# A change to a kernel

A Trainium2 kernel in raw Bass. Each change is traced through the code before it is run; then its result is given, and at the end why.

## The inputs

From the reference program:

~~~python
kernel_name = 'mk_seq_preln_d1_jaxref_r4_4bebd8'
~~~

The reference program's inputs, by name, type and shape:

~~~text
L0_attn_x: float32 [4, 2048, 256]
L0_attn_Wq: float32 [256, 128]
L0_attn_bq: float32 [128]
L0_attn_Wk: float32 [256, 128]
L0_attn_bk: float32 [128]
L0_attn_Wv: float32 [256, 128]
L0_attn_bv: float32 [128]
L0_attn_Wa: float32 [256, 1]
L0_attn_ba: float32 [1]
L0_attn_Wb: float32 [256, 1]
L0_attn_bb: float32 [1]
L0_attn_Wg: float32 [256, 128]
L0_attn_bg: float32 [128]
L0_attn_Wo: float32 [128, 256]
L0_attn_bo: float32 [256]
L0_ffn_gamma_x: float32 [256]
L0_ffn_gamma_slot: float32 [256]
L0_ffn_slot_embeds: float32 [8, 128, 256]
L0_ffn_w1: float32 [256, 1024]
L0_ffn_w2: float32 [1024, 256]
~~~

## The kernel

This version passes the check below. Parts that the changes do not touch are left out, as marked.

~~~python
import math
from contextlib import ExitStack
import concourse.bass as bass
import numpy as np
from concourse import mybir
F32 = mybir.dt.float32
F16 = mybir.dt.float16
ALU = mybir.AluOpType
ACT = mybir.ActivationFunctionType
AX = mybir.AxisListType
P = 128
B = 4
T = 2048
D = 256
C = 128
KD = D // P
# ... lines 17 to 21 left out
E_SLOTS = 1024
HID = 4 * D
NS = E_SLOTS // P
NT = T // P
HS = E_SLOTS // 2
QS = HS // P
NF = HID // P
XW = D + 1
# ... lines 30 to 36 left out
NLV = len(LEVELS)
# ... lines 38 to 44 left out
C_ID, C_BLOCK, C_MASK = 0, P, 2 * P
# ... lines 46 to 55 left out
def attention(nc, block, sem, early, io, x1_dram, X_dram, M_dram, ident_m, ident16, seT, w1s, w2s, XT0, L, cmax, rmax):
    lg_ps, L_ok, cm_ok, rm_ok = early
    with ExitStack() as ctx:
        def sb(name, shape, dt=F32):
            return ctx.enter_context(nc.sbuf_tensor(name, shape, dt))
        def two(name, shape, dt=F32):
            return [sb(f"{name}_{q}_", shape, dt) for q in range(2)]
        taken = [0, 0]
        def room_of_L(z, words):
            flat = L[:, z].rearrange("p t n -> p (t n)")
            at = taken[z]
# ... lines 67 to 70 left out
        ident = const[:, C_ID:C_ID + P]
# ... lines 72 to 137 left out
        slots_g = room_of_L(1, NS * D).rearrange("p (e d) -> p e d", e=NS)
        sp_h, sp_l = [room_of_L(1, NS * D // 2).bitcast(F16).rearrange("p (e d) -> p e d", e=NS) for n in range(2)]
# ... lines 140 to 147 left out
        w1_g = slots_g[:, :, :].rearrange("p e d -> p (e d)").rearrange("p (k n) -> p k n", k=KD)
# ... lines 149 to 151 left out
        def side(ap, l, right):
            return ap.rearrange("p (m two h) -> p m two h", two=2, h=1 << l)[:, :, right, :]
# ... lines 154 to 157 left out
        consts_in, cols_in, pool_consts, dve_consts = (
            sem("consts_in"), sem("cols_in"), sem("pool_consts"), sem("dve_consts"))
        x_in = [sem(f"x_in{q}") for q in range(2)]
        (stats_ok, mv_ok, rstd_a, rstd_ok, shift_ok, xn_ok, xnT_ps, xhT_ok, xlT_ok, kv_ps, kv_ok, kn_ok,
         krn_a, krn_ok, kh_ok, ab_ok, q_ps, q_ok, gate_ps, gate_ok, alpha_ps, db_ok, gam_ok, gbc_ok, kT_ps, kT_ok,
         kk_ps, M_ok, kTg_ok, qTg_ok, khd_ok, moff_ok, xres_ok) = map(sem, (
             "stats_ok mv_ok rstd_a rstd_ok shift_ok xn_ok xnT_ps xhT_ok xlT_ok kv_ps kv_ok kn_ok "
             "krn_a krn_ok kh_ok ab_ok q_ps q_ok gate_ps gate_ok alpha_ps db_ok gam_ok gbc_ok kT_ps kT_ok "
             "kk_ps M_ok kTg_ok qTg_ok khd_ok moff_ok xres_ok").split())
# ... lines 167 to 180 stand in the diff
            for i in range(-4, 0):
                step(i, i % 2)
            with eng.Fori(0, looped) as j:
# ... lines 184 to 191 left out
        def value(eng, v):
            return v if isinstance(v, int) else eng.snap(eng.to_reg(v))
# ... lines 194 to 198 left out
        def _(sp):
# ... lines 200 to 215 left out
            def store_x1(c):
                sp.wait_ge(x1_ok, c + 2)
                sp.dma_start(x1_dram[:, bass.ds(c * P, P), :].rearrange("b p d -> p b d"), x1[:, :, :])\
                    .then_inc(x1_out, 16)
            def store_high(c):
                n = value(sp, c + 1)
                sp.wait_ge(consts_in, N_CONSTS)
                sp.wait_ge(Xh_ok, n)
                sp.dma_start(X_dram[0, :, bass.ds(c * P, P), :].rearrange("b p d -> p b d"), Xh[:, :, :])\
                    .then_inc(X_out, 16)
            def store_low(c):
                n = value(sp, c + 2)
                sp.wait_ge(consts_in, N_CONSTS)
                sp.wait_ge(Xl_ok, n)
                sp.dma_start(X_dram[1, :, bass.ds(c * P, P), :].rearrange("b p d -> p b d"), Xl[:, :, :])\
                    .then_inc(X_out, 16)
            def load_XT0(first, past):
                sp.wait_ge(X_out, 32 * past + 32)
                if first > 0:
                    sp.wait_ge(XT0_in, 32 * XT0_PARTS.index(first) + 32)
                for s in range(2):
                    sp.dma_start_transpose(XT0[:, s * KD:(s + 1) * KD, first * P:past * P],
                                           X_dram[s, 0, first * P:past * P, :]).then_inc(XT0_in, 16)
            load_first(0)
            sp.dma_start(const[:, C_ID:C_ID + P], io["const"][:, C_ID:C_ID + P]).then_inc(ident_in, 16)
# ... lines 241 to 255 left out
                (w1_in, io["L0_ffn_w1"].rearrange("(k p) n -> p k n", p=P)),
                (w2_in, io["L0_ffn_w2"].rearrange("(f p) n -> p f n", p=P)),
            ):
# ... lines 259 to 265 stand in the diff
                if live(i):
                    store_high(i)
                if live(i + 1):
# ... lines 269 to 276 left out
        @block.gpsimd
        def _(pool):
# ... lines 279 to 288 left out
            def norm(c):
# ... lines 290 to 294 left out
                pool.tensor_tensor(shift[:, :], pool_zeros[:, :], mv[:, :, 0], ALU.subtract).then_inc(rstd_a, 1)
# ... lines 296 to 299 left out
            def residual(c, q):
                pool.wait_ge(x_in[q], x_arrived(c, q))
                if isinstance(c, int) and c == 0:
                    pool.wait_ge(consts_in, N_CONSTS)
                if later(c, 2):
                    pool.wait_ge(x1_ok, c)
                pool.tensor_tensor(xres[q][:, :, :], x[q][:, :, :], over_batches(bo[:, :], D), ALU.add)\
                    .then_inc(xres_ok, 1)
# ... lines 308 to 330 left out
            def cut(c, q, n):
                pool.wait_ge(M_ok, c + 1)
                at = C_MASK + n * P
# ... lines 334 to 342 left out
            def output_norm(c):
                n = c + 1
                pool.wait_ge(var2_ok, n)
                pool.tensor_tensor(rvar[:, :], var2[:, :], neg_half[:, :], ALU.pow)
                pool.tensor_tensor(shift2[:, :], pool_zeros[:, :], mv2[:, :, 0], ALU.subtract).then_inc(shift2_a, 1)
                pool.wait_ge(shift2_a, n)
                pool.tensor_tensor(shift2[:, :], shift2[:, :], rvar[:, :], ALU.mult).then_inc(shift2_ok, 1)
# ... lines 350 to 377 left out
        def _(dve):
# ... lines 379 to 445 left out
            def column(c, s):
# ... lines 447 to 453 left out
                dve.tensor_tensor(Zc[:, :, s + 1:], old, tmp[:, :, s + 1:], ALU.subtract).then_inc(col_ok, 1)
            def columns_done(c):
# ... lines 456 to 458 left out
                dve.sem_inc(base_ok, 1)
            def doubling(c, q, n):
                dve.wait_ge(Z_ps, NLV * c + n + 1)
                if n < NCUT:
                    l = CUTS[n]
                    Zr = side(Z[q][:, :, :].rearrange("p b t -> p (b t)"), l, 1)
                    dve.tensor_tensor(Zr, Zr, packed(bank[3][:, 0:B * HP], l), ALU.subtract).then_inc(Z_ok, 1)
                else:
                    Zr = Z[q][0:HP, :, HP:]
                    dve.tensor_tensor(Zr, Zr, bank[3][0:HP, 0:B * HP].rearrange("p (b t) -> p b t", b=B),
                                      ALU.subtract).then_inc(Z_ok, 1)
            def right_side(c, q):
                dve.wait_ge(kr_ps, c + 1)
                dve.tensor_tensor(X0[:, :, :], kvab[q][:, :, C:2 * C], by_batch[0], ALU.subtract).then_inc(X0_ok, 1)
# ... lines 473 to 479 left out
            def weights(c, q):
                dve.wait_ge(sc_ps, c + 1)
                dve.tensor_tensor(PT[:, :, :], by_batch[1], gamb[q][:, :, :], ALU.mult).then_inc(PT_ok, 1)
# ... lines 483 to 485 left out
            def residual(c, q):
                dve.wait_ge(xres_ok, c + 1)
                dve.wait_ge(x1_out, 16 * c + 16)
                if later(c, 1):
                    dve.wait_ge(xf_ok, c)
                for h in range(2):
                    hs = slice(2 * h, 2 * h + 2)
                    dve.wait_ge(y_ps, 2 * c + h + 1)
                    last = dve.tensor_tensor(x1[:, hs, :], xres[q][:, hs, :],
                                             bank[h][:, :].rearrange("p (b d) -> p b d", b=2), ALU.add)
                last.then_inc(x1_ok, 1)
            def statistics(c, h):
# ... lines 498 to 503 left out
                if h == 1:
                    last.then_inc(stats2_ok, 1)
            def moments(c):
                n = value(dve, c + 1)
                dve.wait_ge(dve_consts, 1)
                dve.wait_ge(stats2_ok, n)
                for b in range(B):
                    last = dve.bn_aggr(mv2[:, b, :], stats2[:, b, :])
                last.then_inc(mv2_ok, 1)
                dve.wait_ge(mv2_ok, n)
                dve.scalar_tensor_tensor(guard[:, :], mv2[:, :, 1], RMS_GUARD, rms_eps[:, :], ALU.mult, ALU.add)\
                    .then_inc(guard_ok, 1)
            def variance(c):
                dve.wait_ge(guard_ok, c + 1)
                dve.tensor_tensor(var2[:, :], mv2[:, :, 1], guard[:, :], ALU.max).then_inc(var2_ok, 1)
            def low_part(c):
                dve.wait_ge(Xh_ok, c + 1)
                dve.tensor_tensor(Xl[:, :, :], xf[:, :, :], Xh[:, :, :], ALU.subtract).then_inc(Xl_ok, 1)
            def mixture_weights(step):
                if step == 1:
                    dve.wait_ge(mix_in, N_MIX)
                    dve.scalar_tensor_tensor(gxs[:, :], gx[:, :], math.sqrt(D), gs[:, :], ALU.mult, ALU.mult)\
                        .then_inc(gxs_ok, 1)
# ... lines 527 to 544 stand in the diff
                dve.wait_ge(gxs_ok, 1)
# ... lines 546 to 558 stand in the diff
                dve.tensor_copy(ident16[:, :], ident)
                dve.tensor_copy(Zc[:, :, 0:1], over_batches(const[:, C_EYE:C_EYE + 1], 1))
                dve.tensor_copy(ident_m[:, :], ident).then_inc(dve_consts, 1)
                for w, w2 in ((wkv, wkv2), (wqg, wqg2)):
                    dve.tensor_scalar(w2[0][:, :, :], w[:, :, :], WSCALE, None, ALU.mult).then_inc(dve_consts, 1)
                for n, (w, w2) in enumerate(((wkv, wkv2), (wqg, wqg2))):
                    dve.wait_ge(dve_consts, 3 + n)
                    dve.scalar_tensor_tensor(w2[1][:, :, :], w[:, :, :], WSCALE, w2[0][:, :, :],
                                             ALU.mult, ALU.subtract).then_inc(dve_consts, 1)
            def step(i, q):
                r = 1 - q
                at = i if isinstance(i, int) else None
# ... lines 571 to 652 left out
            def early_maxima(t):
                if t == 0:
                    dve.memset(cmax[:, :], -3.0e38).then_inc(cm_ok, 1)
                dve.wait_ge(L_ok[t % 2], t // 2 + 3)
                dve.wait_ge(cm_ok, t + 1)
                dve.tensor_tensor(cmax[:, 0:HS], cmax[:, 0:HS], L[:, 0, t, :], ALU.max).then_inc(cm_ok, 1)
# ... lines 659 to 663 left out
        def _(act):
# ... lines 665 to 779 left out
            def step(i, q):
                r = 1 - q
                at = i if isinstance(i, int) else None
# ... lines 783 to 839 left out
        def _(pe):
# ... lines 841 to 843 left out
            def turn_x(c, h):
# ... lines 845 to 847 left out
                for k in range(KD):
                    for b in range(2):
                        at = (k * 2 + b) * P
# ... lines 851 to 918 left out
            def doubling(c, q, n):
                done = value(pe, NLV * c + n + 1)
                pe.wait_ge(pool_consts, 1)
                pe.wait_ge(P1T_ok, done)
# ... lines 923 to 972 left out
            def outputs(c, last_one):
# ... lines 974 to 976 left out
                for h in range(2):
                    for b in range(2):
                        last = pe.matmul(bank[h][:, b * D:(b + 1) * D], OT[:, 2 * h + b, :], wo[:, :],
# ... lines 980 to 986 stand in the diff
                        pe.wait_ge(seT_ok, e - 2)
                    half16 = bank[5 + e % 3][:, 0:256].bitcast(F16)
                    for s, part in enumerate((sp_h, sp_l)):
                        for k in range(KD):
                            at = (s * KD + k) * P
                            last = pe.transpose(half16[:, at:at + P], part[:, e, k * P:(k + 1) * P], ident16[:, :])
                    last.then_inc(seT_ps, 1)
            def step(i, q):
                r = 1 - q
                at = i if isinstance(i, int) else None
# ... lines 997 to 1058 left out
            def early_logits(t):
                if t == 0:
                    pe.wait_ge(seT_ok, NS)
                    pe.wait_ge(XT0_in, 32)
                if t in XT0_PARTS:
                    pe.wait_ge(XT0_in, 32 * XT0_PARTS.index(t) + 64)
                pe.wait_ge(L_ok[t % 2], t // 2 + 1)
                c = 0
                for k in range(KD):
                    for sx, ss in PARTS3:
                        last = pe.matmul(bank[4 + t % 4][:, :], XT0[:, sx * KD + k, t * P:(t + 1) * P],
                                         seT[:, ss, k, 0:HS], start=(c == 0), stop=(c == 3 * KD - 1))
                        c += 1
                last.then_inc(lg_ps[t % 2], 1)
            steps(pe, step)
# ... lines 1074 to 1080 stand in the diff
        return v if isinstance(v, int) else eng.snap(eng.to_reg(v))
    with ExitStack() as ctx:
        def sb(name, shape, dt=F32):
            return ctx.enter_context(nc.sbuf_tensor("m_" + name, shape, dt))
        def two(name, shape, dt=F32):
            return [sb(f"{name}{p}", shape, dt) for p in range(2)]
        def sem(name):
            return ctx.enter_context(nc.semaphore("m_" + name))
        def sems(name):
            return [sem(f"{name}{p}") for p in range(2)]
        zero = sb("zero", [P, 1])
        X = sb("X", [P, 2, NT, XS], F16)
        table = sb("table", [P, 2])
        rmin = sb("rmin", [P, NT])
        nrm = sb("nrm", [P, NT])
        mcol = sb("mcol", [P, NS])
        Mb = sb("Mb", [P, E_SLOTS])
# ... lines 1098 to 1105 stand in the diff
        sTl = sb("sTl", [P, KD, HS], F16)
        hf = E
        hh = sb("hh", [P, NF, HS], F16)
# ... lines 1109 to 1122 stand in the diff
        acc = [[wide[2 * v + q // 2][:, 512 * (q % 2):512 * (q % 2) + XW] for q in range(QS)] for v in range(2)]
        sT_bank = wide[0]
        up = [wide[1][:, 512 * p:512 * p + HS] for p in range(2)]
        down = [wide[2][:, 512 * p:512 * p + D] for p in range(2)]
        co = [wide[3][:, 512 * p:512 * p + XW] for p in range(2)]
        pc = sem("pool_consts")
        X_in, XT_in, A_dve, cT_ps, mc_ok, Mb_ps, Mb_ok = map(sem, (
            "X_in XT_in A_dve cT_ps mc_ok Mb_ps Mb_ok").split())
# ... lines 1131 to 1140 stand in the diff
                sp.sem_inc(o_out[p], 16)
            def load_XT(b):
                for s in range(2):
                    sp.dma_start_transpose(XT[:, s * KD:(s + 1) * KD, :],
                                           X_dram[s, bass.ds(b, 1), :, :].rearrange("b t d -> (b t) d"))\
                        .then_inc(XT_in, 16)
            def load_X(b):
                sp.wait_ge(pc, 1)
                with sp.Fori(0, NT) as j:
                    for s in range(2):
# ... lines 1151 to 1167 stand in the diff
                sp.wait_ge(cT_ps, 2 * b + 2)
                load_XT(b + 1)
                done = value(sp, (2 * b + 2) * HB + 2)
                sp.wait_ge(pc, 1)
                sp.wait_ge(B_ps[1], done)
# ... lines 1173 to 1175 left out
            for p in range(2):
                sp.wait_ge(o_out[p], 16 * B * HB + 16)
        @block.gpsimd
        def _(pool):
            pool.wait_ge(X_out, 32 * NCH + 32)
            pool.wait_ge(x1_out, 16 * NCH + 16)
# ... lines 1182 to 1185 left out
            pool.memset(Ph[:, :, D:], WSCALE)
            pool.memset(Pl[:, :, D:], 0.0).then_inc(pc, 1)
        @block.vector
        def _(dve):
            for p in range(2):
# ... lines 1191 to 1197 stand in the diff
            def maxima(b, z, g, t):
                nb, tile, half_at = b + 1, 4 * g + t, slice(z * HS, (z + 1) * HS)
                dve.wait_ge(L_ok[t % 2], (2 * b + z) * HB + 2 * g + t // 2 + 3)
                dve.wait_ge(cm_ok, 2 * NT * b + nb + z * NT + tile)
                dve.tensor_tensor(cmax[:, half_at], cmax[:, half_at], L[:, z, bass.ds(tile, 1), :]
                                  .rearrange("q a n -> q (a n)"), ALU.max).then_inc(cm_ok, 1)
                dve.tensor_reduce(rmax[:, bass.ds(z * NT + tile, 1)], L[:, z, bass.ds(tile, 1), :]
                                  .rearrange("q a n -> q (a n)"), AX.X, ALU.max, negate=True)\
                    .then_inc(rm_ok, 1)
            def first_half(b):
                dve.memset(cmax[:, :], -3.0e38).then_inc(cm_ok, 1)
                with dve.Fori(0, NT // 4) as g:
                    for t in range(4):
                        maxima(b, 0, g, t)
            def batch(b):
# ... lines 1213 to 1217 left out
                def shifted(v, g, t):
                    p, s = t % 2, 2 * b + v
                    dve.wait_ge(E_ok[p], s * HB + 2 * g + t // 2 + 1)
                    dve.tensor_tensor(Dm[p][:, :],
                                      L[:, v, bass.ds(4 * g + t, 1), :]
                                      .rearrange("q a n -> q (a n)"),
                                      Mb[:, v * HS:(v + 1) * HS], ALU.subtract).then_inc(D_ok[p], 1)
                def low(v, g, t):
                    p, s = t % 2, 2 * b + v
                    dve.wait_ge(Eh_ok[p], s * HB + 2 * g + t // 2 + 1)
                    dve.tensor_tensor(El[t % 4][:, :], E[t % 4][:, :], Eh[t % 4][:, :], ALU.subtract)\
                        .then_inc(El_ok[p], 1)
                def slots_out(v, qs):
                    s = 2 * b + v
                    dve.wait_ge(B_ps[1], (s + 1) * HB + 2)
# ... lines 1233 to 1241 left out
                def slots_low(v):
                    dve.wait_ge(sTh_ok, 2 * b + v + 1)
                    dve.tensor_tensor(sTl[:, :, :].rearrange("q k n -> q (k n)"), sT_bank[:, :],
                                      sTh[:, :, :].rearrange("q k n -> q (k n)"), ALU.subtract).then_inc(sTl_ok, 1)
# ... lines 1246 to 1250 left out
                def processed_low(v):
                    for q in range(QS):
                        dve.wait_ge(Ph_ok[q % 2], (2 * b + v) * (QS // 2) + q // 2 + 1)
                        dve.tensor_tensor(Pl[:, v * QS + q, 0:D], down[q % 2], Ph[:, v * QS + q, 0:D],
                                          ALU.subtract).then_inc(Pl_ok[q % 2], 1)
# ... lines 1256 to 1270 left out
                for v in range(2):
# ... lines 1272 to 1285 left out
                    for t in range(4 * loops, NT):
# ... lines 1287 to 1291 left out
                        if v == 0 and t == NT - 2:
                            dve.wait_ge(rm_ok, 2 * NT * nb)
                            dve.tensor_tensor(rmin[:, :], rmax[:, 0:NT], rmax[:, NT:], ALU.min).then_inc(rmin_ok, 1)
                        if v == 0 and t == NT - 1:
                            dve.wait_ge(rmin_ok, nb)
# ... lines 1297 to 1330 stand in the diff
            batch(B - 1)
        @block.scalar
        def _(act):
            act.wait_ge(X_out, 32 * NCH + 32)
            act.wait_ge(x1_out, 16 * NCH + 16)
            act.wait_ge(pc, 1)
            for p in range(2):
                act.sem_inc(E_ok[p], 1)
            def logits_out(b, z, g, t):
                n = value(act, (2 * b + z) * HB + 2 * g + t // 2 + 1)
                act.wait_ge(pc, 1)
                act.wait_ge(lg_ps[t % 2], n)
                act.copy(L[:, z, bass.ds(4 * g + t, 1), :].rearrange("q a n -> q (a n)"),
                         lg[t % 4]).then_inc(L_ok[t % 2], 1)
            def first_half(b):
                with act.Fori(0, NT // 4) as g:
                    for t in range(4):
                        logits_out(b, 0, g, t)
            def batch(b):
                nb = value(act, b + 1)
                def maxima_out(z):
                    act.wait_ge(Mb_ps, 2 * b + z + 1)
                    act.copy(Mb[:, z * HS:(z + 1) * HS], Mb_bank[z][:, 0:HS]).then_inc(Mb_ok, 1)
                def exps(v, g, t):
# ... lines 1355 to 1358 left out
                    act.activation(E[t % 4][:, :], Dm[p][:, :], ACT.Exp, bias=eshift[:, 0:1]).then_inc(E_ok[p], 1)
                def high_exps(v, g, t):
# ... lines 1361 to 1364 left out
                    act.copy(Eh[t % 4][:, :], E[t % 4][:, :]).then_inc(Eh_ok[p], 1)
                def slots_high(v):
                    act.wait_ge(sT_ps, 2 * b + v + 1)
                    act.copy(sTh[:, :, :].rearrange("q k n -> q (k n)"), sT_bank[:, :]).then_inc(sTh_ok, 1)
# ... lines 1369 to 1374 left out
                def hidden_high(v):
                    for p in range(2):
                        act.wait_ge(El_ok[p], (2 * b + 2) * HB + 2)
                    hidden(v, 0)
                    for f in range(NF):
                        if f + 1 < NF:
                            hidden(v, f + 1)
                        act.wait_ge(hf_ok[f % 2], (2 * b + v) * (NF // 2) + f // 2 + 1)
                        act.copy(hh[:, f, :], hf[f % 4][:, :]).then_inc(hh_ok[f % 2], 1)
                def processed_high(v):
# ... lines 1385 to 1400 stand in the diff
                maxima_out(0)
                with act.Fori(0, NT // 4 - 2) as g:
                    for t in range(4):
# ... lines 1404 to 1410 left out
                for v in range(2):
# ... lines 1412 to 1421 left out
                    with act.Fori(0, loops) as g:
# ... lines 1423 to 1426 left out
                        if t + 1 < NT:
                            exps(v, 0, t + 1)
                        high_exps(v, 0, t)
# ... lines 1430 to 1448 stand in the diff
            batch(B - 1)
        @block.tensor
        def _(pe):
            pe.wait_ge(pc, 1)
# ... lines 1453 to 1458 stand in the diff
                for k in range(KD):
                    for sx, ss in PARTS3:
                        last = pe.matmul(lg[t % 4], XT[:, sx * KD + k, bass.ds((4 * g + t) * P, P)],
                                         seT[:, ss, k, z * HS:(z + 1) * HS],
# ... lines 1463 to 1465 left out
            def first_half(b):
                pe.wait_ge(XT_in, 32 * b + 32)
                for t in range(4):
                    if t == 2:
                        for p in range(2):
                            pe.wait_ge(o_ok[p], HB * b + 1)
# ... lines 1472 to 1475 left out
            def batch(b):
                nb = value(pe, b + 1)
                def turn_maxima(z):
                    pe.wait_ge(cm_ok, 2 * NT * b + nb + (z + 1) * NT)
                    for e in range(QS):
                        at = z * HS + e * P
# ... lines 1482 to 1489 left out
                for t in range(4):
                    logits(b, 1, 0, t)
                    if t == 1:
                        for p in range(2):
                            pe.wait_ge(Tl_ok[p], HB * b + 1)
# ... lines 1495 to 1499 left out
                def dispatch(v, g, t, first=False):
                    p = t % 2
                    pe.wait_ge(El_ok[p], (2 * b + v) * HB + 2 * g + t // 2 + 3)
# ... lines 1503 to 1519 left out
                def hidden(v):
                    s = 2 * b + v
                    pe.wait_ge(sTl_ok, s + 1)
                    for f in range(NF):
# ... lines 1524 to 1526 left out
                        for k in range(KD):
                            for sw, ss in PARTS3:
                                last = pe.matmul(up[f % 2], w1s[:, sw, k, f * P:(f + 1) * P], sT[ss][:, k, :],
# ... lines 1530 to 1532 left out
                def processed(v):
                    s = 2 * b + v
                    for q in range(QS):
                        pe.wait_ge(Pl_ok[q % 2], s * (QS // 2) + q // 2 + 1)
                        c = 0
                        for f in range(NF):
                            if q == 0:
                                pe.wait_ge(hl_ok[f % 2], s * (NF // 2) + f // 2 + 3)
                            for sh, sw in PARTS3:
                                last = pe.matmul(down[q % 2], hT[sh][:, f, q * P:(q + 1) * P], w2s[:, sw, f, :],
# ... lines 1543 to 1565 stand in the diff
                pe.wait_ge(pc, 1)
                pe.wait_ge(X_in, arrived)
                pe.wait_ge(Mb_ok, 2 * b + 1)
# ... lines 1569 to 1571 left out
                with pe.Fori(0, NT // 4 - 2) as g:
# ... lines 1573 to 1592 left out
                turn(0, 0)
                processed(1)
                turn(0, 1)
                cut_to = value(pe, nb * QS + 1)
# ... lines 1597 to 1608 stand in the diff
            batch(B - 1)
def build(nc, io, out):
    with ExitStack() as ctx:
        x1_dram = nc.dram_tensor("x1_dram", (B, T, D), F32, kind="Internal").ap()
        M_dram = nc.dram_tensor("M_dram", (NBK, BS, B, BS), F32, kind="Internal").ap()
        X_dram = nc.dram_tensor("X_dram", (2, B, T, D), F16, kind="Internal").ap()
        def sb(name, shape, dt=F32):
            return ctx.enter_context(nc.sbuf_tensor(name, shape, dt))
        ident = sb("ident", [P, P])
        ident16 = sb("ident16", [P, P], F16)
        seT = sb("seT", [P, 2, KD, E_SLOTS], F16)
        w1s = sb("w1s", [P, 2, KD, HID], F16)
        w2s = sb("w2s", [P, 2, NF, D], F16)
        XT = sb("XT", [P, 2 * KD, T], F16)
        L = sb("L", [P, 2, NT, HS])
        cmax = sb("cmax", [P, E_SLOTS])
        rmax = sb("rmax", [P, 2 * NT])
        def sem(name):
            return ctx.enter_context(nc.semaphore("a_" + name))
# ... lines 1628 to 1634 stand in the diff
def kernel(**inputs):
    import numpy as _np
    import concourse.bacc as _bacc
# ... lines 1638 to 1649 left out
~~~

## The check

Each version is built for the chip and then run in the instruction-level simulator with its race detector on. The run must end, and the outputs must be finite and agree with the reference within bounds. A version can fail by a data race, a semaphore race, a deadlock, NaN or inf, wrong values, a read of memory that it has not written, or a refusal by the build. The simulator fills memory that was never written with NaN and refuses most reads of bytes that still belong to an earlier tile.

## Change 1, to the kernel above

~~~diff
--- before.py
+++ after.py
@@ -167,14 +167,14 @@
         (M_out, Mrep_in, tmp_ok, col_ok, base_ok, Z0_ok, ZT_ps, ZT_ok, P1T_ps, P1T_ok, Z_ps, Z_ok) = map(sem, (
             "M_out Mrep_in tmp_ok col_ok base_ok Z0_ok ZT_ps ZT_ok P1T_ps P1T_ok Z_ps Z_ok").split())
         (kr_ps, rt_ps, X0_ok, S_ok, U_ps, U_ok, UT_ps, UT_ok, R_ps, R_ok, sc_ps, PT_ok, OT_ps, OT_ok, y_ps, x1_ok,
-         x1_out, stats2_ok, mv2_ok, guard_ok, var2_ok, rvar_ok, shift2_a, shift2_ok, xf_ok, Xh_ok, Xl_ok,
+         x1_out, stats2_ok, mv2_ok, guard_ok, var2_ok, shift2_a, shift2_ok, xf_ok, Xh_ok, Xl_ok,
          X_out) = map(sem, (
              "kr_ps rt_ps X0_ok S_ok U_ps U_ok UT_ps UT_ok R_ps R_ok sc_ps PT_ok OT_ps OT_ok y_ps x1_ok "
-             "x1_out stats2_ok mv2_ok guard_ok var2_ok rvar_ok shift2_a shift2_ok xf_ok Xh_ok Xl_ok X_out").split())
-        (ident_in, XT0_in, mix_in, sq_ok, sn_g, srn_ok, gxs_ok, slg_ok, slh_ok, sll_ok,
-         w1g_ok, w1h_ok, w2h_ok, seT_ps, seT_ok) = map(sem, (
-             "ident_in XT0_in mix_in sq_ok sn_g srn_ok gxs_ok slg_ok slh_ok sll_ok "
-             "w1g_ok w1h_ok w2h_ok seT_ps seT_ok").split())
+             "x1_out stats2_ok mv2_ok guard_ok var2_ok shift2_a shift2_ok xf_ok Xh_ok Xl_ok X_out").split())
+        (ident_in, XT0_in, mix_in, sq_ok, sn_g, srn_ok, gxs_ok, slots_ok,
+         w1_ok, w2h_ok, seT_ps, seT_ok) = map(sem, (
+             "ident_in XT0_in mix_in sq_ok sn_g srn_ok gxs_ok slots_ok "
+             "w1_ok w2h_ok seT_ps seT_ok").split())
         N_CONSTS = 13 * 16
         N_MIX = 6 * 16
         def steps(eng, step, looped=NCH // 2 - 2):
@@ -259,7 +259,7 @@
                 sp.dma_start(dst, src, allow_slow_non_contiguous=True).then_inc(mix_in, 16)
             def step(i, q):
                 if isinstance(i, int) and i == NCH - 2:
-                    sp.wait_ge(sll_ok, 1)
+                    sp.wait_ge(slots_ok, 3)
                     load_XT0(0, XT0_PARTS[0])
                 if isinstance(i, int) and i == NCH - 1:
                     load_XT0(XT0_PARTS[0], XT0_PARTS[1])
@@ -527,18 +527,18 @@
                     for k in range(KD):
                         last = dve.tensor_scalar(w1_g[:, k, :], w1_in[:, k, :], gx_col[:, k:k + 1], WSCALE,
                                                  ALU.mult, ALU.mult)
-                    last.then_inc(w1g_ok, 1)
+                    last.then_inc(w1_ok, 1)
                 elif step == 2:
                     dve.tensor_scalar(w2s[:, 0, :, :], w2_in, WSCALE, None, ALU.mult).then_inc(w2h_ok, 1)
                 elif step == 3:
-                    dve.wait_ge(w1g_ok, 1)
-                    dve.tensor_copy(w1s[:, 0, :, :], w1_g).then_inc(w1h_ok, 1)
+                    dve.wait_ge(w1_ok, 1)
+                    dve.tensor_copy(w1s[:, 0, :, :], w1_g).then_inc(w1_ok, 1)
                 elif step == 4:
                     dve.wait_ge(w2h_ok, 1)
                     dve.scalar_tensor_tensor(w2s[:, 1, :, :], w2_in, WSCALE, w2s[:, 0, :, :],
                                              ALU.mult, ALU.subtract)
                 elif step == 5:
-                    dve.wait_ge(w1h_ok, 1)
+                    dve.wait_ge(w1_ok, 2)
                     dve.tensor_tensor(w1s[:, 1, :, :], w1_g, w1s[:, 0, :, :], ALU.subtract)
             def slots_scaled():
                 dve.wait_ge(srn_ok, 1)
@@ -546,13 +546,13 @@
                 for e in range(NS):
                     last = dve.scalar_tensor_tensor(slots_g[:, e, :], slots_in[:, e, :], srn[:, e:e + 1], gxs[:, :],
                                                     ALU.mult, ALU.mult)
-                last.then_inc(slg_ok, 1)
+                last.then_inc(slots_ok, 1)
             def slots_high():
-                dve.wait_ge(slg_ok, 1)
-                dve.tensor_copy(sp_h[:, :, :], slots_g[:, :, :]).then_inc(slh_ok, 1)
+                dve.wait_ge(slots_ok, 1)
+                dve.tensor_copy(sp_h[:, :, :], slots_g[:, :, :]).then_inc(slots_ok, 1)
             def slots_low():
-                dve.wait_ge(slh_ok, 1)
-                dve.tensor_tensor(sp_l[:, :, :], slots_g[:, :, :], sp_h[:, :, :], ALU.subtract).then_inc(sll_ok, 1)
+                dve.wait_ge(slots_ok, 2)
+                dve.tensor_tensor(sp_l[:, :, :], slots_g[:, :, :], sp_h[:, :, :], ALU.subtract).then_inc(slots_ok, 1)
             def prepare():
                 dve.wait_ge(consts_in, N_CONSTS)
                 dve.wait_ge(ident_in, 16)
@@ -980,7 +980,7 @@
                                          start=True, stop=True)
                     last.then_inc(y_ps, 1)
             def turn_slots(es):
-                pe.wait_ge(sll_ok, 1)
+                pe.wait_ge(slots_ok, 3)
                 pe.wait_ge(dve_consts, 2)
                 for e in es:
                     if e >= 3:
@@ -1074,7 +1074,7 @@
             for t in range(NT):
                 early_logits(t)
         return X_out, x1_out
-def moe(nc, block, early, handed, x1_dram, X_dram, ident, seT, w1s, w2s, XT, L, cmax, rmax, out):
+def moe(nc, block, early, handed, x1_dram, X_dram, ident, ident16, seT, w1s, w2s, XT, L, cmax, rmax, out):
     lg_ps, L_ok, cm_ok, rm_ok = early
     X_out, x1_out = handed
     def value(eng, v):
@@ -1098,8 +1098,10 @@
         eshift = sb("eshift", [P, 1])
         Dm = two("Dm", [P, HS])
         E = [sb(f"E{u}", [P, HS]) for u in range(4)]
-        Eh = [sb(f"Eh{u}", [P, HS], F16) for u in range(4)]
-        El = [sb(f"El{u}", [P, HS], F16) for u in range(4)]
+        Eh_room, El_room = sb("Eh", [P, 4 * HS], F16), sb("El", [P, 4 * HS], F16)
+        Eh = [Eh_room[:, u * HS:(u + 1) * HS] for u in range(4)]
+        El = [El_room[:, u * HS:(u + 1) * HS] for u in range(4)]
+        Wh = [Eh_room[:, 0:E_SLOTS], Eh_room[:, E_SLOTS:], El_room[:, 0:E_SLOTS], El_room[:, E_SLOTS:]]
         rden = sb("rden", [P, QS])
         sl = sb("sl", [P, QS, D])
         sTh = sb("sTh", [P, KD, HS], F16)
@@ -1109,14 +1111,14 @@
         hl = sb("hl", [P, NF, HS], F16)
         Ph = sb("Ph", [P, NS, XS], F16)
         Pl = sb("Pl", [P, NS, XS], F16)
-        Ec = two("Ec", [P, E_SLOTS])
-        Th = two("Th", [P, E_SLOTS], F16)
+        Wl = [sb(f"Wl{u}", [P, E_SLOTS], F16) for u in range(4)]
+        Th = [sb(f"Th{u}", [P, NS, P], F16) for u in range(4)]
         Tl = two("Tl", [P, E_SLOTS], F16)
         cden = two("cden", [P, 1])
         x1t = two("x1t", [P, D])
         o = two("o", [P, D])
         wide = [ctx.enter_context(nc.psum_tensor(f"m_wide{n}", [P, 1024], F32)) for n in range(4)]
-        tp = wide[0:2]
+        tp = [wide[p][:, 0:E_SLOTS // 2].bitcast(F16) for p in range(2)]
         lg = [wide[2 + u // 2][:, 512 * (u % 2):512 * (u % 2) + HS] for u in range(4)]
         cT_bank = wide[0::2]
         Mb_bank = wide[1::2]
@@ -1131,10 +1133,13 @@
         rmin_ok = sem("rmin_ok")
         rd_ok, sl_ok, sT_ps, sTh_ok, sTl_ok = map(sem, "rd_ok sl_ok sT_ps sTh_ok sTl_ok".split())
         (D_ok, E_ok, Eh_ok, El_ok, B_ps, up_ps, hf_ok, hh_ok, hl_ok, dn_ps, Ph_ok, Pl_ok,
-         Ec_ok, tp_ps, Th_ok, Tl_ok, co_ps, cd_ok, o_ok, o_out, x1_in) = [sems(x) for x in (
+         tp_ps, Tl_ok, co_ps, cd_ok, o_ok, o_out, x1_in) = [sems(x) for x in (
              "D_ok E_ok Eh_ok El_ok B_ps up_ps hf_ok hh_ok hl_ok dn_ps Ph_ok Pl_ok "
-             "Ec_ok tp_ps Th_ok Tl_ok co_ps cd_ok o_ok o_out x1_in").split()]
+             "tp_ps Tl_ok co_ps cd_ok o_ok o_out x1_in").split()]
         HB = NT // 2
+        QB = NT // 4
+        Ec_ok, Wh_ok, Wl_ok, turning = map(sem, "Ec_ok Wh_ok Wl_ok turning".split())
+        T_in = [sem(f"T_in{u}") for u in range(4)]
         @block.sync
         def _(sp):
             for p in range(2):
@@ -1151,17 +1156,45 @@
                         sp.dma_start(X[:, s, bass.ds(j, 1), 0:D].rearrange("q a d -> q (a d)"),
                                      X_dram[s, bass.ds(b, 1), bass.ds(j * P, P), :]
                                      .rearrange("b q d -> (b q) d")).then_inc(X_in, 16)
+            def turn(b, k, t):
+                m = value(sp, b * NT + 4 * k + t + 1)
+                n = value(sp, b * HB + 2 * k + t // 2 + 1)
+                sp.wait_ge(pc, 1)
+                sp.wait_ge(co_ps[t % 2], n)
+                sp.sem_inc(turning, 1)
+                sp.wait_ge(Wh_ok, m)
+                sp.sem_inc(turning, 1)
+                sp.dma_start_transpose(Th[t][:, :, :], Wh[t]).then_inc(T_in[t], 16)
+            def residual(b, k, t):
+                p, h = t % 2, 2 * k + t // 2
+                n = value(sp, b * HB + h + 1)
+                at = value(sp, h * 2 * P + p * P)
+                sp.wait_ge(pc, 1)
+                sp.wait_ge(o_ok[p], n)
+                sp.dma_start(x1t[p][:, :], x1_dram[bass.ds(b, 1), bass.ds(at, P), :]
+                             .rearrange("b q d -> (b q) d")).then_inc(x1_in[p], 16)
+            def result(b, k, t):
+                p, h = t % 2, 2 * k + t // 2
+                n = value(sp, b * HB + h + 2)
+                at = value(sp, h * 2 * P + p * P)
+                sp.wait_ge(pc, 1)
+                sp.wait_ge(o_ok[p], n)
+                sp.dma_start(out[bass.ds(b, 1), bass.ds(at, P), :]
+                             .rearrange("b q d -> (b q) d"), o[p][:, :]).then_inc(o_out[p], 16)
             def results(b):
-                with sp.Fori(0, HB) as h:
-                    n = value(sp, b * HB + h + 1)
-                    for p in range(2):
-                        sp.wait_ge(o_ok[p], n)
-                        sp.dma_start(x1t[p][:, :], x1_dram[bass.ds(b, 1), bass.ds(h * 2 * P + p * P, P), :]
-                                     .rearrange("b q d -> (b q) d")).then_inc(x1_in[p], 16)
-                    for p in range(2):
-                        sp.wait_ge(o_ok[p], n + 1)
-                        sp.dma_start(out[bass.ds(b, 1), bass.ds(h * 2 * P + p * P, P), :]
-                                     .rearrange("b q d -> (b q) d"), o[p][:, :]).then_inc(o_out[p], 16)
+                for t in range(4):
+                    turn(b, 0, t)
+                for t in range(2):
+                    residual(b, 0, t)
+                with sp.Fori(0, QB - 1) as k:
+                    for t in range(4):
+                        result(b, k, t)
+                        residual(b, k if t < 2 else k + 1, (t + 2) % 4)
+                        turn(b, k + 1, t)
+                for t in range(4):
+                    result(b, QB - 1, t)
+                    if t < 2:
+                        residual(b, QB - 1, t + 2)
             sp.sem_inc(XT_in, 32)
             load_X(0)
             with sp.Fori(0, B - 1) as b:
@@ -1191,7 +1224,6 @@
                 dve.sem_inc(El_ok[p], 2)
                 dve.sem_inc(hl_ok[p], 2)
                 dve.sem_inc(Pl_ok[p], 1)
-                dve.sem_inc(Tl_ok[p], 1)
                 dve.sem_inc(o_ok[p], 1)
             dve.wait_ge(X_out, 32 * NCH + 32)
             dve.wait_ge(x1_out, 16 * NCH + 16)
@@ -1297,34 +1329,42 @@
                             dve.tensor_scalar(nrm[:, :], rmin[:, :], ESHIFT, None, ALU.add).then_inc(A_dve, 1)
                         if v == 1 and t < 4 * loops + QS:
                             slots_out(0, [t - 4 * loops])
+                def split_weights(k, t):
+                    row = L[:, :, bass.ds(4 * k + t, 1), :].rearrange("q z a n -> q z (a n)")
+                    m, done = b * QB + k + 1, b * NT + 4 * k + t + 1
+                    dve.wait_ge(Ec_ok, done)
+                    dve.wait_ge(T_in[t], 16 * m)
+                    dve.tensor_copy(Wh[t].rearrange("q (z n) -> q z n", z=2), row).then_inc(Wh_ok, 1)
+                    dve.wait_ge(Wh_ok, done)
+                    dve.wait_ge(tp_ps[t % 2], b * HB + 2 * k + t // 2 + 1)
+                    dve.tensor_tensor(Wl[t][:, :].rearrange("q (z n) -> q z n", z=2), row,
+                                      Wh[t].rearrange("q (z n) -> q z n", z=2), ALU.subtract).then_inc(Wl_ok, 1)
                 slots_low(0)
                 slots_out(1, range(QS))
                 hidden_low(0)
                 slots_low(1)
                 processed_low(0)
+                split_weights(0, 0)
                 hidden_low(1)
-                def low_weights(h, p):
-                    n = b * HB + h + 1
-                    dve.wait_ge(Th_ok[p], n)
-                    dve.tensor_tensor(Tl[p][:, :], tp[p][:, :], Th[p][:, :], ALU.subtract).then_inc(Tl_ok[p], 1)
                 def finish(h, p):
                     n = b * HB + h + 1
-                    dve.wait_ge(co_ps[p], n)
+                    dve.wait_ge(co_ps[p], n + 1)
                     dve.reciprocal(cden[p][:, :], co[p][:, D:D + 1]).then_inc(cd_ok[p], 1)
                     dve.wait_ge(cd_ok[p], n)
                     dve.wait_ge(x1_in[p], 16 * n)
                     dve.wait_ge(o_out[p], 16 * n)
                     dve.scalar_tensor_tensor(o[p][:, :], co[p][:, 0:D], cden[p][:, 0:1], x1t[p][:, :],
                                              ALU.mult, ALU.add).then_inc(o_ok[p], 1)
-                low_weights(0, 0)
+                split_weights(0, 1)
                 processed_low(1)
-                low_weights(0, 1)
-                with dve.Fori(0, HB - 1) as h:
-                    for p in range(2):
-                        finish(h, p)
-                        low_weights(h + 1, p)
-                for p in range(2):
-                    finish(HB - 1, p)
+                for t in range(2, 4):
+                    split_weights(0, t)
+                with dve.Fori(0, QB - 1) as k:
+                    for t in range(4):
+                        finish(2 * k + t // 2, t % 2)
+                        split_weights(k + 1, t)
+                for t in range(4):
+                    finish(2 * (QB - 1) + t // 2, t % 2)
             with dve.Fori(0, B - 1) as b:
                 batch(b)
                 first_half(dve.snap(b + 1))
@@ -1385,16 +1425,14 @@
                     for q in range(QS):
                         act.wait_ge(dn_ps[q % 2], (2 * b + v) * (QS // 2) + q // 2 + 1)
                         act.copy(Ph[:, v * QS + q, 0:D], down[q % 2]).then_inc(Ph_ok[q % 2], 1)
-                def weights(h, p):
-                    n = value(act, b * HB + h + 1)
-                    act.wait_ge(pc, 1)
-                    act.wait_ge(tp_ps[p], n)
-                    act.activation(Ec[p][:, :].rearrange("q (z n) -> q z n", z=2), L[:, :, bass.ds(2 * h + p, 1), :].rearrange("q z a n -> q z (a n)"),
-                                   ACT.Exp, bias=nrm[:, bass.ds(2 * h + p, 1)]).then_inc(Ec_ok[p], 1)
-                def high(h, p):
-                    n = b * HB + h + 1
+                def weights(k, t):
+                    row = L[:, :, bass.ds(4 * k + t, 1), :].rearrange("q z a n -> q z (a n)")
+                    act.activation(row, row, ACT.Exp, bias=nrm[:, bass.ds(4 * k + t, 1)]).then_inc(Ec_ok, 1)
+                def low_turned(k, t):
+                    p, n = t % 2, b * HB + 2 * k + t // 2 + 1
                     act.wait_ge(tp_ps[p], n + 1)
-                    act.copy(Th[p][:, :], tp[p][:, :]).then_inc(Th_ok[p], 1)
+                    act.wait_ge(co_ps[p], n)
+                    act.copy(Tl[p][:, :], tp[p]).then_inc(Tl_ok[p], 1)
                 for t in range(4):
                     logits_out(b, 1, 0, t)
                 act.activation(table[:, 0:1], zero[:, :], ACT.Exp)
@@ -1430,19 +1468,23 @@
                 slots_high(0)
                 act.wait_ge(A_dve, nb)
                 weights(0, 0)
+                weights(0, 1)
                 hidden_high(0)
                 slots_high(1)
                 processed_high(0)
                 hidden_high(1)
-                high(0, 0)
+                low_turned(0, 0)
                 act.activation(table[:, 1:2], zero[:, :], ACT.Exp)
-                weights(0, 1)
+                weights(0, 2)
                 processed_high(1)
-                with act.Fori(0, HB - 1) as h:
-                    for p in range(2):
-                        weights(h + 1, p)
-                        high(h + p, 1 - p)
-                high(HB - 1, 1)
+                weights(0, 3)
+                low_turned(0, 1)
+                with act.Fori(0, QB - 1) as k:
+                    for t in range(4):
+                        weights(k + 1, t)
+                        low_turned(k + (t + 2) // 4, (t + 2) % 4)
+                for t in range(2, 4):
+                    low_turned(QB - 1, t)
             with act.Fori(0, B - 1) as b:
                 batch(b)
                 first_half(act.snap(b + 1))
@@ -1453,6 +1495,9 @@
             for p in range(2):
                 pe.sem_inc(B_ps[p], 2)
                 pe.sem_inc(tp_ps[p], 1)
+                pe.sem_inc(co_ps[p], 1)
+            for u in range(4):
+                pe.sem_inc(T_in[u], 16)
             def logits(b, z, g, t):
                 pe.wait_ge(L_ok[t % 2], (2 * b + z) * HB + 2 * g + t // 2 + 1)
                 c = 0
@@ -1543,23 +1588,23 @@
                                                  start=(c == 0), stop=(c == 3 * NF - 1))
                                 c += 1
                         last.then_inc(dn_ps[q % 2], 1)
-                def turn(h, p):
-                    n = b * HB + h + 1
-                    pe.wait_ge(Ec_ok[p], n)
+                def turn(k, t):
+                    p, n = t % 2, b * HB + 2 * k + t // 2 + 1
+                    pe.wait_ge(Wl_ok, b * NT + 4 * k + t + 1)
                     pe.wait_ge(Tl_ok[p], n)
                     for e in range(NS):
-                        last = pe.transpose(tp[p][:, e * P:(e + 1) * P], Ec[p][:, e * P:(e + 1) * P], ident[:, :])
+                        last = pe.transpose(tp[p][:, e * P:(e + 1) * P], Wl[t][:, e * P:(e + 1) * P], ident16[:, :])
                     last.then_inc(tp_ps[p], 1)
-                def combine(h, p):
-                    n = b * HB + h + 1
+                def combine(k, t):
+                    p, n = t % 2, b * HB + 2 * k + t // 2 + 1
                     pe.wait_ge(Tl_ok[p], n + 1)
+                    pe.wait_ge(T_in[t], 16 * (b * QB + k + 2))
                     pe.wait_ge(o_ok[p], n)
                     c = 0
                     for e in range(NS):
                         es = slice(e * P, (e + 1) * P)
-                        for a, pp in ((Th, Ph), (Th, Pl), (Tl, Ph)):
-                            last = pe.matmul(co[p], a[p][:, es], pp[:, e, 0:XW], start=(c == 0),
-                                             stop=(c == 3 * NS - 1))
+                        for a, pp in ((Th[t][:, e, :], Ph), (Th[t][:, e, :], Pl), (Tl[p][:, es], Ph)):
+                            last = pe.matmul(co[p], a, pp[:, e, 0:XW], start=(c == 0), stop=(c == 3 * NS - 1))
                             c += 1
                     last.then_inc(co_ps[p], 1)
                 arrived = value(pe, 32 * NT * nb)
@@ -1597,12 +1642,14 @@
                 pe.wait_ge(pc, 1)
                 for p in range(2):
                     pe.wait_ge(Pl_ok[p], cut_to)
-                with pe.Fori(0, HB - 1) as h:
-                    for p in range(2):
-                        combine(h, p)
-                        turn(h + 1, p)
-                for p in range(2):
-                    combine(HB - 1, p)
+                with pe.Fori(0, QB - 1) as k:
+                    for t in range(4):
+                        combine(k, t)
+                        turn(k + (t + 2) // 4, (t + 2) % 4)
+                for t in range(4):
+                    combine(QB - 1, t)
+                    if t < 2:
+                        turn(QB - 1, t + 2)
             with pe.Fori(0, B - 1) as b:
                 batch(b)
                 first_half(pe.snap(b + 1))
@@ -1628,7 +1675,7 @@
         early = [[sem(f"lg_ps{p}") for p in range(2)], [sem(f"L_ok{p}") for p in range(2)], sem("cm_ok"), sem("rm_ok")]
         block = ctx.enter_context(nc.Block())
         handed = attention(nc, block, sem, early, io, x1_dram, X_dram, M_dram, ident, ident16, seT, w1s, w2s, XT, L, cmax, rmax)
-        moe(nc, block, early, handed, x1_dram, X_dram, ident, seT, w1s, w2s, XT, L, cmax, rmax, out)
+        moe(nc, block, early, handed, x1_dram, X_dram, ident, ident16, seT, w1s, w2s, XT, L, cmax, rmax, out)
 _INS = ["L0_attn_x", "L0_attn_Wq", "L0_attn_bq", "L0_attn_Wk", "L0_attn_bk", "L0_attn_Wv", "L0_attn_bv",
         "L0_attn_Wa", "L0_attn_ba", "L0_attn_Wb", "L0_attn_bb", "L0_attn_Wg", "L0_attn_bg", "L0_attn_Wo",
         "L0_attn_bo", "L0_ffn_gamma_x", "L0_ffn_gamma_slot", "L0_ffn_slot_embeds", "L0_ffn_w1", "L0_ffn_w2"]
~~~

### Trace

1. Hunks in order.
 - Attention semaphores: `rvar_ok` goes; `slg_ok/slh_ok/sll_ok` merge into `slots_ok` (1, 2, 3); `w1g_ok/w1h_ok` merge into `w1_ok` (1, 2). The waits in sp, dve and pe follow.
 - `moe` takes `ident16`.
 - SBUF: `Eh_room`/`El_room` back `Eh`/`El` and are aliased as `Wh[0..3]`. `Ec` goes, `Wl` x4 arrives, and `Th` becomes four [P, NS, P].
 - PSUM: `tp[p]` is the first 512 words of `wide[p]`, viewed as F16.
 - Semaphores: `Ec_ok` becomes single, `Wh_ok`, `Wl_ok`, `turning`, `T_in[4]` are new, and `Th_ok` goes.
 - sp: `turn` issues DMA transposes; `residual` and `result` are restaged.
 - dve start: `dve.sem_inc(Tl_ok[p], 1)` is removed.
 - dve: `split_weights` replaces `low_weights`; `finish` waits `co_ps` at n + 1.
 - act: exp runs in place in `L`; `low_turned` now increments `Tl_ok`.
 - pe start: adds `co_ps` 1 and `T_in[u]` 16. `turn` and `combine` are renumbered.
 - `build` passes `ident16`.

2. Does the slot merge keep its order? `slots_scaled` gives 1, `slots_high` waits 1 and gives 2, `slots_low` waits 2 and gives 3. sp and `turn_slots` wait for 3. All increments come from dve, each behind the wait on the previous one. `w1_ok` goes 1 at step 1, waited at step 3, then 2, waited at step 5. `rvar_ok` has no printed use in `output_norm`; lines 350 to 377 are left out, but a remaining use there would be a NameError. Nothing printed uses it. These close.

3. Sizes and operands. `Wh[0]` is Eh_room columns 0:1024, i.e. `Eh[0]` and `Eh[1]`; `Wh[2]` is the first half of El_room. `tp[p]` is 512 fp32 words = 1024 F16 = 2 KiB, one bank; eight transposes of 128 F16 fill it. An F16 transpose writes its input dtype uncast, and each 128-element run is even and aligned, so the Trainium skill's PSUM page allows it. The DMA transpose is issued from SP with a 2-byte dtype, 128 partitions and an SBUF destination. SBUF change per partition: Ec -8192, Th +4096, Wl +8192, so +4096 B. The total cannot be formed from the printed lines.

4. Is Wh free when dve first writes it? `split_weights(0, 0)` follows `slots_out(1, ...)`, which waits `B_ps[1]` at (s + 1) * HB + 2, the last dispatch of v = 1. The Trainium skill's tensor engine page has MATMULs completing in program order, so both parities have read `Eh` and `El`. Later, `dve.wait_ge(T_in[t], 16 * m)` covers reuse: for b = 0, k = 0 it needs 16 (pe's initial increment); at k = 1 it needs 32 (the DMA of k = 0). The initial 16 precedes any DMA increment, through dve's wait and `Wh_ok`.

5. Is `Wl[t]` free? At k = 1, t = 0 the wait is `tp_ps[0]` >= 3. With the initial 1, turn(0,0) gives 2 and turn(0,2) gives 3. That covers turn(0,0), the previous reader of `Wl[0]`.

6. Who supplies the first `Tl_ok`? pe's `turn(0, 0)` for b = 0 has `p, n = 0, 1` and runs `pe.wait_ge(Tl_ok[p], n)`, needing 1. The only increment printed after the change is `act.copy(Tl[p][:, :], tp[p]).then_inc(Tl_ok[p], 1)`. Before it stands `act.wait_ge(tp_ps[p], n + 1)`, i.e. tp_ps[0] >= 2. pe gives tp_ps 1 at the start; 2 comes only from `last.then_inc(tp_ps[p], 1)` at the end of turn(0,0). So turn(0,0) waits for low_turned(0,0), which waits for turn(0,0).

7. Is an initial increment placed elsewhere? Checking each engine's opening:
 - dve: `El_ok` 2, `hl_ok` 2, `Pl_ok` 1, `o_ok` 1; the `Tl_ok` line is deleted and not replaced.
 - act: `for p in range(2): act.sem_inc(E_ok[p], 1)`, then directly `def logits_out`. No `Tl_ok`.
 - pe: `B_ps` 2, `tp_ps` 1, `co_ps` 1, then `T_in`. No `Tl_ok`.
 - sp: `o_out` 16 and `XT_in` 32.
 - pool: lines 1182 to 1185 are left out, between the waits and the memsets. They are unchanged. In the old version the count had dve's 1 plus one per `low_weights`, and old `turn(h, p)` waited exactly b * HB + h + 1, needing low_weights(h - 1, p). A second hidden increment would have let a transpose overwrite `tp[p]` while dve read it. The passing version therefore rules a hidden increment out.

8. Is there an even earlier wait? In pe's `batch(b)`, after `logits(b, 1, 0, t)` with t == 1, the lines are `for p in range(2): pe.wait_ge(Tl_ok[p], HB * b + 1)`. For b = 0 that is Tl_ok >= 1 on both parities. pe has not reached any `turn`, so act cannot have passed `low_turned`. pe stops there. act then stops in `logits_out(0, 1, 0, 2)` on `lg_ps[0]`, before its exps. dve stops on the matching `L_ok`, and sp waits on counts that come later. Nothing else can raise `Tl_ok`.

9. Do the counts agree elsewhere? `combine(0, 0)` needs Tl_ok[0] >= 2, which is low_turned(0,0) plus an initial 1; the next batch's wait HB * b + 1 = 9 needs eight copies plus 1. Every reader assumes the missing 1. By contrast `co_ps` was given its 1 on pe: low_turned waits n, finish waits n + 1, and sp's `turn` for t = 0 waits 1. That is consistent.

10. Remaining places. `residual(b, 0, 0)` waits o_ok[0] >= 1, given by dve; `result` waits for 2, given by `finish`. In-place exp: act writes an L row after `A_dve` and after its own exps, which waited for `D_ok`; dve's read waits for `Ec_ok`. Next batch's `logits_out` comes behind pe's turns, which waited for `Wl_ok`. None of these fails before pe's stop.

11. Weighing. No race or illegal operand shows in the printed lines before batch 0. The missing initial `Tl_ok` is certain on every schedule and is met at pe's t == 1 wait in the first batch. The forecast is a hang.

Verdict before the run: it deadlocks (chance of passing: 3 in 100).

### Result

The version deadlocked.

~~~text
DeadlockException: Deadlock detected!
simulate(): machine quiescent with 7 timeline(s) still parked — deadlock:
  Core 0: ACT waits for PE, PE waits for ACT.
  The program has branches, so an instruction said to be still to come may never run.
  Core 0: ACT is stuck at I-5839 (TensorCopy, kernel.py:1383): a_lg_ps0 (Sem100) is 9 and must be >= 10. PE I-6954 (Matmult, kernel.py:1506) adds 1 on each pass of its loop, and PE is stuck in that loop at I-6967; 11 more instructions would add to it.
  Core 0: PE is stuck at I-6967 (EventSemaphore, just before kernel.py:1527): m_Tl_ok0 (Sem236) is 0 and must be >= 1. ACT I-6262 (TensorCopy, kernel.py:1435) would add 1, but comes 213 instructions after I-5839, where ACT is stuck; 7 more instructions would add to it.
  Core 0: PL is stuck at I-9960 (EventSemaphore, just after kernel.py:1220): barrier_Pool_Activation_PE_DVE_SP_gather (Sem96) is 0 and must be >= 4. ACT I-9951 (Drain, just after kernel.py:1435) would add 1, but comes 508 instructions after I-5839, where ACT is stuck; 3 more instructions would add to it.
  Core 0: DVE is stuck at I-4384 (TensorReduce, kernel.py:1248): m_cT_ps (Sem200) is 0 and must be >= 1. PE I-6978 (Matmult, kernel.py:1527) would add 1, but comes 5 instructions after I-6967, where PE is stuck; 3 more instructions would add to it.
  Core 0: SP is stuck at I-10013 (FusedRegOps, just before kernel.py:1149): m_cT_ps (Sem200) is 0 and must be >= 2. PE I-6978 (Matmult, kernel.py:1527) would add 1, but comes 5 instructions after I-6967, where PE is stuck; 3 more instructions would 
~~~

## Trying a fix

Step 6 found this, and step 8 its place: PE waits at I-6967 for `m_Tl_ok0` at 1 and sees 0; ACT, at I-5839, has `a_lg_ps0` at 9 and needs 10. `Tl_ok` needs its initial 1, best from ACT, its new producer.

~~~diff
--- before.py
+++ after.py
@@ -1377,4 +1377,5 @@
             for p in range(2):
                 act.sem_inc(E_ok[p], 1)
+                act.sem_inc(Tl_ok[p], 1)
             def logits_out(b, z, g, t):
                 n = value(act, (2 * b + z) * HB + 2 * g + t // 2 + 1)
~~~

With 1 on both parities, PE passes the t == 1 wait, `turn(0, 0)` finds its 1, and `combine(0, 0)` still needs `low_turned(0, 0)` for 2. The next batch needs 9, which is 1 plus eight copies. The counts of `T_in`, `co_ps`, `tp_ps` and `o_ok` also close. What remains is risk that the hang hid: left-out lines, and the untried path from `Wh` through the DMA transposes to `Th`. A pass is likely. Chance of passing: 88 in 100.

The patched version passed the check.

The pass confirms that one initial `Tl_ok` per parity was all that the simulator found missing, and that the renumbered `turn`, `low_turned` and `combine` run through all batches; it was not run on a chip. The patch cures the fault and gives up no part of the change. The `Wh` alias, the `T_in` counts and the in-place exp ran within the whole, and no run tested one of them alone.

## Why change 1 failed

The rule that decides the case is in the code: a wait for 1 whose only increments lie behind that same wait can never be met. Before the change, the vector engine's initial `dve.sem_inc(Tl_ok[p], 1)` met the first waits on `Tl_ok`. The Trainium skill's page on debugging hangs names unsatisfiable semaphore waits as a cause of hangs, so a chip would hang too (not run).

The trace in hindsight. The forecast was right. Step 8 decided it, with the removed increment established in steps 6 and 7; it named the wait on both parities and the scalar engine's stop on `lg_ps[0]`.

Step 8 has one false detail: "dve stops on the matching `L_ok`". The message has the vector engine waiting for `m_cT_ps` to reach 1, at 0.

Step 7 inferred that left-out Pool lines add no `Tl_ok`; the value 0 in the message settles that. Step 10's "its own exps, which waited for `D_ok`" rests on left-out lines. The deadlock left the doubts about the `Wh` alias, `T_in` and the in-place exp open; the patched version passed the simulator with that code.

To carry over. When a change moves a semaphore's increments to another engine and deletes its initial `sem_inc`, look for the replacement, and test the earliest wait on that semaphore, here one in an earlier phase than the rewritten code, with the count starting from 0.
